# Transformer block: rotary attention, then a top-2 mixture of eight experts

A Trainium2 kernel in raw Bass, and a series of changes to it. Each change is traced through the code, then its result is given.

The kernel runs four batches of 1024 tokens through attention with 16 heads and then through eight experts with two chosen per token. For each batch `prep` normalises, builds q, k and `V`, and stores three bf16 parts of q and k to `qk_scr`; `exact` computes row maxima only when `exact_flag` is set, and `stack` loads the parts back as `Qs` and `Ks`. `attention` walks 32 steps: the tensor engine fills the two halves of `S`, the scalar engine writes `probs`, and the value matmuls accumulate in `OP`, with the experts of the batch before interleaved into the same steps. The sync engine issues all printed DMAs, among them the load of `X1` and the store out of `acc`. Each engine runs its own instruction stream, and semaphores with counts that grow with the batch number order the streams.

## The inputs

The reference program's inputs, by name, type and shape:

~~~text
L0_attn_x: float32 [4, 1024, 256]
L0_attn_Wq: float32 [256, 256]
L0_attn_bq: float32 [256]
L0_attn_Wk: float32 [256, 256]
L0_attn_bk: float32 [256]
L0_attn_Wv: float32 [256, 256]
L0_attn_bv: float32 [256]
L0_attn_Wo: float32 [256, 256]
L0_attn_bo: float32 [256]
L0_ffn_norm_weight: float32 [256]
L0_ffn_gate_weight: bfloat16 [8, 256]
L0_ffn_gate_bias: bfloat16 [8]
L0_ffn_mlp1_weight: bfloat16 [8, 512, 256]
L0_ffn_mlp1_bias: bfloat16 [8, 512]
L0_ffn_mlp2_weight: bfloat16 [8, 256, 256]
L0_ffn_mlp2_bias: bfloat16 [8, 256]
~~~

## The kernel

This version passes the check below. Parts that the changes do not touch are left out, as marked.

~~~python
from contextlib import ExitStack
import concourse.bass as bass
from concourse import mybir
FP32 = mybir.dt.float32
FP32R = mybir.dt.float32r
BF16 = mybir.dt.bfloat16
INT32 = mybir.dt.int32
ALU = mybir.AluOpType
ACT = mybir.ActivationFunctionType
AX_X = mybir.AxisListType.X
P = 128
B, L, E = 4, 1024, 256
H, HD = 16, 16
NE, TOPK, FI = 8, 2, 256
LIMIT, ALPHA, EPS = 7.0, 1.702, 1e-5
CT = E // P
TT = L // P
HG = 4
NG = H // HG
KT = L // P
STEPS = NG * KT
NCH = L // 512
SROWS = 6 * HD
MROWS = 2
VW = HD + 1
SCALE = HD ** -0.5
SAFE_SCORE = 30.0
Q_PARTS = (0, 0, 0, 1, 1, 2)
K_PARTS = (0, 1, 2, 0, 1, 0)
def block_kernel(nc, x, wqk, bqk, wv, bv, wo, nw, gate, gate_b, w1, b1, w2, b2, rope, ident_in, heads_in, rank_in,
                 out, safe_score=SAFE_SCORE):
    ctx = ExitStack()
    with ctx:
        def sb(name, shape, dt):
            return ctx.enter_context(nc.sbuf_tensor(name, shape, dt))
        def ps(name, shape, dt):
            return ctx.enter_context(nc.psum_tensor(name, shape, dt))
        def sem(name):
            return ctx.enter_context(nc.semaphore(name))
        def scratch(name, shape, dt):
            return nc.dram_tensor(name, shape, dt, kind="Internal").ap()
        qk_scr = scratch("qk_scr", (B, 2, 3, E, L), BF16)
        m_scr = scratch("m_scr", (B, MROWS, H, L), BF16)
        sum_scr = scratch("sum_scr", (B * NG, HG, L), FP32)
# ... lines 45 to 64 left out
        X = sb("X", [P, TT, E], FP32)
        X1 = sb("X1", [P, TT, E], FP32)
        xnT = sb("xnT", [P, CT, L], FP32)
        V = sb("V", [P, KT, H, VW], FP32)
# ... lines 69 to 71 left out
        O = sb("O", [P, NG, L], FP32)
# ... lines 73 to 94 left out
        scr16 = ffn[:, :].bitcast(BF16)
        parts = [scr16[:, i * 3 * L:(i + 1) * 3 * L].rearrange("p (a t) -> p a t", a=3) for i in (0, 1)]
        sq = scr16[:, 6 * L:7 * L]
        nf = scr16[:, 0:2 * L].rearrange("p (t c) -> p t c", c=E)
# ... lines 99 to 119 left out
        pick = sb("pick", [P, TT, NE], FP32)
        pickm = sb("pickm", [P, TT], FP32)
        oh1 = sb("oh1", [P, TT, NE], FP32)
        oh2 = sb("oh2", [P, TT, NE], FP32)
        lg2 = sb("lg2", [P, TT, NE], FP32)
        dtop = sb("dtop", [P, TT], FP32)
        etop = sb("etop", [P, TT], FP32)
        w_1 = sb("w_1", [P, TT], FP32)
        w_2 = sb("w_2", [P, TT], FP32)
        comb = sb("comb", [P, TT, NE], FP32)
        combh = sb("combh", [P, TT, NE], FP32)
        combT = ffn[0:NE, L:2 * L]
        S = ps("S", [P, 2, L], FP32)
        OP = ps("OP", [P, L], FP32)
        A = ps("A", [P, 512], FP32)
        BB = ps("BB", [P, 512], FP32)
        c_ld = sem("c_ld")
        passed = sem("passed")
        c_set = sem("c_set")
        x_ld = sem("x_ld")
        stat1, aggr1, var1_s, rstd1_s, xn_s = (sem(n) for n in ("stat1", "aggr1", "var1_s", "rstd1_s", "xn_s"))
        xt_mm, xnT_a, xnT_v = sem("xt_mm"), sem("xnT_a"), sem("xnT_v")
        qk_mm, qk_b, qk_sw, qk_sin, qk_cos, qk_rot = (sem(n) for n in ("qk_mm", "qk_b", "qk_sw", "qk_sin", "qk_cos", "qk_rot"))
        qk_p1, qk_sq, qk_r1, qk_p2, qk_p3 = (sem(n) for n in ("qk_p1", "qk_sq", "qk_r1", "qk_p2", "qk_p3"))
        scr_w = [sem("scr_w0"), sem("scr_w1")]
        nrm_mm, nrm_red, nsq_s, nsqa_s, bound_s, flag_s = (sem(n) for n in ("nrm_mm", "nrm_red", "nsq_s", "nsqa_s", "bound_s", "flag_s"))
        v_mm, v_done = sem("v_mm"), sem("v_done")
        ex_ld = [sem("ex_ld0"), sem("ex_ld1")]
        ex_mm, ex_red, ex_t = sem("ex_mm"), sem("ex_red"), sem("ex_t")
        m_set, m_w = sem("m_set"), sem("m_w")
        st_ld = [sem("st_ld0"), sem("st_ld1")]
        s_done, exp_done, av_done = sem("s_done"), sem("exp_done"), sem("av_done")
        o_ev, sum_w, sum_r, rec_s, rec_w, rec_r, on_s = (sem(n) for n in ("o_ev", "sum_w", "sum_r", "rec_s", "rec_w", "rec_r", "on_s"))
        x1_ld, y_mm, x1_s = sem("x1_ld"), sem("y_mm"), sem("x1_s")
        stat2, aggr2, var2_s, rstd2_s, xc_s = (sem(n) for n in ("stat2", "aggr2", "var2_s", "rstd2_s", "xc_s"))
        ss_s, ms_s, rrms_s, nf_s, nft_mm, nfT_a, nfT_v = (sem(n) for n in ("ss_s", "ms_s", "rrms_s", "nf_s", "nft_mm", "nfT_a", "nfT_v"))
        lg_mm, gating, dtop_s, etop_s, comb_s, ct_mm, combT_s, b2_mm, acc_s = (
            sem(n) for n in ("lg_mm", "gating", "dtop_s", "etop_s", "comb_s", "ct_mm", "combT_s", "b2_mm", "acc_s"))
        w1_ld = [sem("w1_ld0"), sem("w1_ld1")]
        w2_ld = [sem("w2_ld0"), sem("w2_ld1")]
        w2_s = sem("w2_s")
        m1_mm, g_s, l_s, th_s, t1_s, act_s, hi_s, lo_s, m2_mm, m2_ev = (
            sem(n) for n in ("m1_mm", "g_s", "l_s", "th_s", "t1_s", "act_s", "hi_s", "lo_s", "m2_mm", "m2_ev"))
        cb_s, fo_s, x2_s, out_w = sem("cb_s"), sem("fo_s"), sem("x2_s"), sem("out_w")
        CONST_LOADS = 15
        N_CONST_SET = 9
        M2 = STEPS
        x_v = x.rearrange("b (t p) c -> b p t c", p=P)
        out_v = out.rearrange("b (t p) c -> b p t c", p=P)
        block = ctx.enter_context(nc.Block())
        def wait_apart(engine, *waits):
            for signal, value in waits:
                engine.wait_ge(signal, value)
            engine.sem_inc(passed, 1)
        @block.sync
        def _(sp):
            for dst, src in (
                (wqk_sb[:, :, :], wqk.rearrange("(c p) n -> p c n", p=P)), (bqk_sb[:, :], bqk),
                (wv_sb[:, :, :], wv.rearrange("(c p) n -> p c n", p=P)), (bv_sb[:, :], bv[None, :].to_broadcast([P, E])),
                (wo_sb[:, :, :], wo.rearrange("g p n -> p g n")), (nw_sb[:, :], nw[None, :].to_broadcast([P, E])),
                (gate_sb[:, :, :], gate.rearrange("(c p) n -> p c n", p=P)),
                (gate_b_sb[:, :], gate_b[None, :].to_broadcast([P, NE])),
                (b1_sb[:, :, :, :], b1), (b2_sb[:, :], b2), (cos_sb[:, :], rope[0]), (sin_sb[:, :], rope[1]),
                (ident[:, :], ident_in), (rank[:, :], rank_in[None, :].to_broadcast([P, NE])),
            ):
                sp.dma_start(dst, src).then_inc(c_ld, 16)
            sp.dma_start(th_sb[0][:, 0:P], heads_in).then_inc(c_ld, 16)
            def load_x(b):
                sp.dma_start(X[:, :, :], x_v[b]).then_inc(x_ld, 16)
            def load_expert(fb, e):
                sp.dma_start(W1[:, e % 2, :, :], w1[e]).then_inc(w1_ld[e % 2], 16)
                sp.dma_start(W2b[:, e % 2, :, :], w2[e]).then_inc(w2_ld[e % 2], 16)
            def stack(b, g, slot, signal, shifts):
                for blk, (qp, kp) in enumerate(zip(Q_PARTS, K_PARTS)):
                    for t, dst, part in ((0, Qs, qp), (1, Ks, kp)):
                        src = qk_scr[b, t, part, HG * HD * g:HG * HD * (g + 1), :].rearrange("(j d) t -> d j t", d=HD)
                        sp.dma_start(dst[HD * blk:HD * (blk + 1), slot, :, :], src).then_inc(signal, 16)
                if shifts:
                    sp.dma_start(Qs[SROWS:SROWS + MROWS, slot, :, :], m_scr[b, :, HG * g:HG * (g + 1), :]).then_inc(signal, 16)
            def prep(b):
                for i in range(4):
                    sp.wait_ge(qk_p3, 4 * b + i + 1)
                    sp.dma_start(qk_scr[b, i // 2, :, P * (i % 2):P * (i % 2 + 1), :].rearrange("a p t -> p a t"),
                                 parts[i % 2]).then_inc(scr_w[i % 2], 16)
            def exact(b):
                wait_apart(sp, (scr_w[0], 32 * (b + 1)), (scr_w[1], 32 * (b + 1)), (flag_s, b + 1))
                flag = sp.value_load(exact_flag[0:1, bass.ds(b, 1)], min_val=0, max_val=1)
                with sp.If(flag > 0):
                    for g in range(NG):
                        if g >= 2:
                            sp.wait_ge(ex_mm, 128 * b + 32 * (g - 1))
                        stack(b, g, g % 2, ex_ld[g % 2], False)
                with sp.If(flag < 1):
                    sp.sem_inc(ex_ld[0], 384)
                    sp.sem_inc(ex_ld[1], 384)
                sp.wait_ge(m_set, 2 * (b + 1))
                sp.dma_start(m_scr[b].rearrange("r h t -> h r t"), Mt[:, :, :]).then_inc(m_w, 16)
                sp.wait_ge(m_w, 16 * (b + 1))
                stack(b, 0, 0, st_ld[0], True)
                stack(b, 1, 1, st_ld[1], True)
            def sums(b, g):
                G = NG * b + g
                sp.wait_ge(o_ev, G + 1)
                for j in range(HG):
                    sp.dma_start(sum_scr[G, j:j + 1, :], O[32 * j + HD:32 * j + HD + 1, g, :]).then_inc(sum_w, 16)
                sp.wait_ge(sum_w, 64 * (G + 1))
                sp.dma_start(sums_c[:, :], sum_scr[G].rearrange("h (j t) -> (h j) t", t=32)).then_inc(sum_r, 16)
                sp.wait_ge(rec_s, G + 1)
                sp.dma_start(rec_scr[G].rearrange("h (j t) -> (h j) t", t=32), rec_c[:, :]).then_inc(rec_w, 16)
                sp.wait_ge(rec_w, 16 * (G + 1))
                sp.wait_ge(on_s, G) if not (isinstance(G, int) and G == 0) else None
                for j in range(HG):
                    sp.dma_start(rec_b[32 * j:32 * (j + 1), :],
                                 rec_scr[G, j:j + 1, :].to_broadcast([32, L])).then_inc(rec_r, 16)
            def attention(b, fb):
                for s in range(STEPS):
                    g, kt = divmod(s, KT)
                    if fb is not None and s % 4 == 3 and s // 4 + 2 < NE:
                        e = s // 4
                        wait_apart(sp, (m1_mm, 64 * fb + 8 * (e + 1)))
                        sp.wait_ge(w2_s, NE * fb + e + 1)
                        load_expert(fb, e + 2)
                    if kt == KT - 1:
                        if g < 2:
                            sp.wait_ge(s_done, 128 * b + 32 * (g + 1))
                            stack(b, g + 2, g % 2, st_ld[g % 2], True)
                        sums(b, g)
            def experts_alone(fb):
                for e in range(NE - 2):
                    sp.wait_ge(m1_mm, 64 * fb + 8 * (e + 1))
                    sp.wait_ge(w2_s, NE * fb + e + 1)
                    load_expert(fb, e + 2)
            def store(fb):
                sp.wait_ge(x2_s, 2 * (fb + 1))
                sp.dma_start(out_v[fb], acc[:, :, :]).then_inc(out_w, 16)
            def load_x1(b):
                sp.dma_start(X1[:, :, :], x_v[b]).then_inc(x1_ld, 16)
            load_x(0)
            prep(0)
            exact(0)
            sp.wait_ge(xn_s, TT)
            load_x(1)
            load_x1(0)
            load_expert(0, 0)
            load_expert(0, 1)
            attention(0, None)
            with sp.Fori(1, B) as b:
                prep(b)
                exact(b)
                sp.wait_ge(xn_s, TT * (b + 1))
                sp.dma_start(X[:, :, :], x_v[bass.ds((b + 1) % B, 1)].rearrange("o p t c -> (o p) t c")).then_inc(x_ld, 16)
                attention(b, b - 1)
                store(b - 1)
                sp.wait_ge(x2_s, 2 * b)
                load_x1(b)
                load_expert(b, 0)
                load_expert(b, 1)
            experts_alone(B - 1)
            store(B - 1)
            sp.wait_ge(out_w, 16 * B)
            sp.wait_ge(x_ld, 16 * (B + 1))
        @block.tensor
        def _(pe):
            mm = nc.tensor.matmul
            def prep(b):
                if not isinstance(b, int):
                    pe.wait_ge(exp_done, 128 * b)
                for c in range(CT):
                    for t in range(TT):
                        if c == 0:
                            pe.wait_ge(xn_s, TT * b + t + 1)
# ... lines 291 to 294 left out
                for i in range(4):
# ... lines 296 to 302 left out
                    if i >= 1:
                        norms(b, i - 1)
                for hf in range(2):
                    pe.wait_ge(qk_b, 4 * b + 3 + hf)
                    for t in range(4):
                        for c in range(CT):
                            last = mm(S[:, hf, E * t:E * (t + 1)], xnT[:, c, P * (4 * hf + t):P * (4 * hf + t + 1)],
                                      wv_sb[:, c, :], start=c == 0, stop=c == CT - 1)
                    last.then_inc(v_mm, 1)
                    if hf == 0:
                        norms(b, 3)
            def norms(b, i):
                pe.wait_ge(qk_sq, 4 * b + i + 1)
                if i >= 1:
                    pe.wait_ge(nrm_red, 8 * b + 2 * i)
                mm(A[:, :], same_head[:, :], sq[:, 0:512], start=True, stop=True)
                mm(BB[:, :], same_head[:, :], sq[:, 512:1024], start=True, stop=True).then_inc(nrm_mm, 1)
            def exact(b):
                wait_apart(pe, (v_done, 2 * (b + 1)), (flag_s, b + 1))
                flag = pe.value_load(exact_flag[0:1, bass.ds(b, 1)], min_val=0, max_val=1)
                with pe.If(flag > 0):
                    for g in range(NG):
                        pe.wait_ge(ex_ld[g % 2], 384 * b + 192 * (g // 2 + 1))
                        for j in range(HG):
                            for t in range(TT):
                                i = 32 * g + 8 * j + t
                                if i >= 2:
                                    pe.wait_ge(ex_red, 128 * b + i - 1)
                                for n in range(NCH):
                                    last = mm(S[:, i % 2, 512 * n:512 * (n + 1)],
                                              Qs[0:SROWS, g % 2, j, P * t:P * (t + 1)],
                                              Ks[0:SROWS, g % 2, j, 512 * n:512 * (n + 1)], start=True, stop=True)
                                last.then_inc(ex_mm, 1)
                    pe.wait_ge(ex_red, 128 * (b + 1))
                    for t in range(TT):
                        last = nc.tensor.transpose(S[0:H, 0, P * t:P * (t + 1)], mx[:, t, :], ident[:, :])
                    last.then_inc(ex_t, 1)
                with pe.If(flag < 1):
                    pe.sem_inc(ex_mm, 128)
                    pe.sem_inc(ex_t, 1)
                pe.wait_ge(m_set, 2 * (b + 1))
            def post(b):
                pe.wait_ge(on_s, NG * (b + 1))
                for hf in range(2):
                    for t in range(4):
                        tok = P * (4 * hf + t)
                        for g in range(NG):
                            last = mm(S[:, hf, E * t:E * (t + 1)], O[:, g, tok:tok + P], wo_sb[:, g, :],
                                      start=g == 0, stop=g == NG - 1)
                    last.then_inc(y_mm, 1)
                for c, bank in ((0, A), (1, BB)):
                    for t in range(TT):
                        if c == 0:
                            pe.wait_ge(nf_s, TT * b + t + 1)
                        last = nc.tensor.transpose(bank[:, :].bitcast(BF16)[:, P * t:P * (t + 1)],
                                                   nf[:, t, P * c:P * (c + 1)], identb[:, :])
                    last.then_inc(nft_mm, 1)
                pe.wait_ge(nfT_a, b + 1)
                pe.wait_ge(nfT_v, b + 1)
                for t in range(TT):
                    for c in range(CT):
                        last = mm(OP[:, NE * t:NE * (t + 1)], nfT[:, c, P * t:P * (t + 1)], gate_sb[:, c, :],
                                  start=c == 0, stop=c == CT - 1)
                last.then_inc(lg_mm, 1)
                pe.wait_ge(comb_s, 3 * (b + 1))
                for t in range(TT):
                    last = nc.tensor.transpose(OP[0:NE, P * t:P * (t + 1)], comb[:, t, :], ident[:, :])
                last.then_inc(ct_mm, 1)
                pe.wait_ge(combT_s, b + 1)
                for hf in range(2):
                    for t in range(4):
                        tok = P * (4 * hf + t)
                        last = mm(S[:, hf, E * t:E * (t + 1)], combT[:, tok:tok + P], b2f[:, :], start=True, stop=True)
                    last.then_inc(b2_mm, 1)
            def scores(b, s, j):
                g, kt = divmod(s, KT)
                if j == 0 and kt == 0:
                    pe.wait_ge(st_ld[g % 2], 416 * b + 208 * (g // 2 + 1))
                if 4 * s + j >= 2:
                    pe.wait_ge(exp_done, 128 * b + 4 * s + j - 1)
                elif not isinstance(b, int):
                    pe.wait_ge(acc_s, 2 * b - 1 + j)
                for n in range(NCH):
                    last = mm(S[:, j % 2, 512 * n:512 * (n + 1)], Ks[0:SROWS + MROWS, g % 2, j, P * kt:P * (kt + 1)],
                              Qs[0:SROWS + MROWS, g % 2, j, 512 * n:512 * (n + 1)], start=True, stop=True)
                last.then_inc(s_done, 1)
            def values(b, s, n):
                g, kt = divmod(s, KT)
                if n == 0:
                    pe.wait_ge(exp_done, 128 * b + 4 * (s + 1))
                    if kt == 0 and not (isinstance(b, int) and b == 0 and g == 0):
                        pe.wait_ge(o_ev, NG * b + g)
                for j in range(HG):
                    last = mm(OP[32 * j:32 * j + VW, 512 * n:512 * (n + 1)], V[:, kt, HG * g + j, :],
                              probs[:, s % 2, j, 512 * n:512 * (n + 1)], start=kt == 0, stop=kt == KT - 1)
                if n == NCH - 1:
                    last.then_inc(av_done, 1)
            def expert_up(fb, s):
                u, it = divmod(s, 2)
                e, n = divmod(u, NCH)
                if n == 0 and it == 0:
                    pe.wait_ge(w1_ld[e % 2], 16 * (4 * fb + e // 2 + 1))
                if s >= 3:
                    pe.wait_ge(m2_ev, 2 * (M2 * fb + s - 2))
                for gl, bank in ((0, A), (1, BB)):
                    if gl and s >= 1:
                        pe.wait_ge(l_s, STEPS * fb + s)
                    if not gl and 1 <= s < 3:
                        pe.wait_ge(g_s, STEPS * fb + s)
                    for c in range(CT):
                        last = mm(bank[:, :], W1[:, e % 2, c, FI * gl + P * it:FI * gl + P * (it + 1)],
                                  nfT[:, c, 512 * n:512 * (n + 1)], start=c == 0, stop=c == CT - 1)
                    last.then_inc(m1_mm, 1)
            def expert_down(fb, s):
                if s < 2:
# ... lines 418 to 423 left out
                if s < STEPS:
                    pe.wait_ge(g_s, STEPS * fb + s + 1)
                else:
                    pe.wait_ge(m2_ev, 2 * (M2 * fb + s - 2))
                for q in range(2):
# ... lines 429 to 436 left out
            def attention(b, fb):
                for j in range(HG):
                    scores(b, 0, j)
                for s in range(STEPS):
                    for j in range(HG):
                        if s + 1 < STEPS:
                            scores(b, s + 1, j)
                        if j == 0 and fb is not None:
                            expert_up(fb, s)
                        if j == 1:
                            values(b, s, 0)
                        if j == 2 and fb is not None:
                            expert_down(fb, s)
                        if j == 3:
                            values(b, s, 1)
                if fb is not None:
                    expert_down(fb, STEPS)
                    expert_down(fb, STEPS + 1)
            pe.wait_ge(c_ld, 16 * (CONST_LOADS))
            pe.wait_ge(c_set, N_CONST_SET)
            prep(0)
# ... lines 458 to 469 left out
        @block.scalar
        def _(act):
            def prep(b):
                act.wait_ge(xt_mm, 2 * b + 1)
                nc.scalar.copy(xnT[:, 0, :], S[:, 0, :]).then_inc(xnT_a, 1)
                def biased(i):
                    act.wait_ge(qk_mm, 4 * b + i + 1)
                    if i >= 2:
                        act.wait_ge(qk_sw, 4 * b + i - 1)
                        act.wait_ge(qk_cos, 4 * b + i - 1)
                    nc.scalar.activation(qb[i % 2], S[:, i % 2, :], ACT.Identity, bias=bqk_sb[:, i:i + 1]).then_inc(qk_b, 1)
                biased(0)
                for i in range(4):
                    if i < 3:
                        biased(i + 1)
                    act.wait_ge(qk_rot, 4 * b + i + 1)
                    if i >= 2:
                        act.wait_ge(scr_w[i % 2], 32 * b + 16)
                    nc.scalar.copy(parts[i % 2][:, 0, :], rot[i % 2]).then_inc(qk_p1, 1)
                    if i >= 1:
                        act.wait_ge(nrm_mm, 4 * b + i)
                    nc.scalar.activation(sq, rot[i % 2], ACT.Square).then_inc(qk_sq, 1)
                    act.wait_ge(qk_r1, 4 * b + i + 1)
                    nc.scalar.copy(parts[i % 2][:, 1, :], sw[i % 2]).then_inc(qk_p2, 1)
            def post(b):
                for t in range(TT):
                    act.wait_ge(xc_s, TT * b + t + 1)
                    if not (isinstance(b, int) and b == 0 and t == 0):
                        act.wait_ge(ss_s, TT * b + t)
                    nc.scalar.activation(sqs[:, :], xc[:, t, :], ACT.Square, accum_out=ss[:, t:t + 1]).then_inc(ss_s, 1)
                act.wait_ge(nft_mm, 2 * b + 1)
                nc.scalar.copy(nfT[:, 0, :], A[:, :].bitcast(BF16)).then_inc(nfT_a, 1)
                act.wait_ge(dtop_s, b + 1)
                nc.scalar.activation(etop[:, :], dtop[:, :], ACT.Exp).then_inc(etop_s, 1)
            def exps(b, s, j):
                act.wait_ge(s_done, 128 * b + 4 * s + j + 1)
                if j == 0 and s >= 2:
                    act.wait_ge(av_done, STEPS * b + s - 1)
                nc.scalar.activation(probs[:, s % 2, j, :], S[:, j % 2, :], ACT.Exp, scale=SCALE).then_inc(exp_done, 1)
            def tanh(fb, s):
                act.wait_ge(g_s, STEPS * fb + s + 1)
                if s >= 2:
                    act.wait_ge(act_s, STEPS * fb + s - 1)
                nc.scalar.activation(th_sb[s % 2], g_sb[s % 2], ACT.Tanh, scale=ALPHA / 2).then_inc(th_s, 1)
            def attention(b, fb):
                for j in range(HG):
                    exps(b, 0, j)
                for s in range(STEPS):
                    if s + 1 < STEPS:
                        exps(b, s + 1, 0)
                        exps(b, s + 1, 1)
                    if fb is not None:
                        tanh(fb, s)
                    if s + 1 < STEPS:
                        exps(b, s + 1, 2)
                        exps(b, s + 1, 3)
            act.wait_ge(c_ld, 16 * (CONST_LOADS))
            prep(0)
            attention(0, None)
            with act.Fori(1, B) as b:
                prep(b)
                post(b - 1)
# ... lines 532 to 536 left out
        def _(pool):
            def prep(b):
                pool.wait_ge(var1_s, b + 1)
                nc.gpsimd.tensor_tensor(rstd1[:, :], var1[:, :], half_pow[:, :], ALU.pow).then_inc(rstd1_s, 1)
                for i in range(4):
                    pool.wait_ge(qk_b, 4 * b + i + 1)
                    if i >= 2:
                        pool.wait_ge(qk_r1, 4 * b + i - 1)
                        pool.wait_ge(qk_sq, 4 * b + i - 1)
                    nc.gpsimd.tensor_tensor(rot[i % 2], qb[i % 2], cos_sb[:, :], ALU.mult).then_inc(qk_cos, 1)
                wait_apart(pool, (nsq_s, b + 1))
                nc.gpsimd.partition_all_reduce(nsqa[:, :], nsq2[:, :], P, bass.bass_isa.ReduceOp.max).then_inc(nsqa_s, 1)
            def normalise(b, g):
                G = NG * b + g
                pool.wait_ge(rec_r, 64 * (G + 1))
                nc.gpsimd.tensor_tensor(O[:, g, :], O[:, g, :], rec_b[:, :], ALU.mult).then_inc(on_s, 1)
            def post(b):
                pool.wait_ge(var2_s, b + 1)
                nc.gpsimd.tensor_tensor(rstd2[:, :], var2[:, :], half_pow[:, :], ALU.pow).then_inc(rstd2_s, 1)
                pool.wait_ge(ms_s, b + 1)
                nc.gpsimd.tensor_tensor(rrms[:, :], ms[:, :], half_pow[:, :], ALU.pow).then_inc(rrms_s, 1)
            def convert(fb, e):
                wait_apart(pool, (w2_ld[e % 2], 16 * (4 * fb + e // 2 + 1)), *[(m2_mm, M2 * fb + 4 * (e - 1))][:e // 2])
                nc.gpsimd.tensor_copy(W2[:, e % 2, :, :], W2b[:, e % 2, :, :]).then_inc(w2_s, 1)
            def low(fb, s):
                u, it = divmod(s, 2)
                if u >= 2:
                    pool.wait_ge(m2_mm, M2 * fb + 2 * (u - 1))
                pool.wait_ge(hi_s, STEPS * fb + s + 1)
                nc.gpsimd.tensor_tensor(act_lo[:, u % 2, it, :], act_sb[s % 2], act_hi[:, u % 2, it, :].bitcast(FP32),
                                        ALU.subtract).then_inc(lo_s, 1)
            def experts(b, fb):
                for s in range(STEPS):
                    if fb is not None:
                        if s == 0:
                            convert(fb, 0)
                            convert(fb, 1)
                        low(fb, s)
                        if s % 4 == 1 and s >= 5 and s // 4 + 1 < NE:
                            convert(fb, s // 4 + 1)
                    if b is not None and s >= KT and s % KT == 5:
                        normalise(b, s // KT - 1)
                if b is not None:
                    normalise(b, NG - 1)
            pool.wait_ge(c_ld, 16 * (CONST_LOADS))
            pool.wait_ge(c_set, N_CONST_SET)
            prep(0)
            experts(0, None)
            with pool.Fori(1, B) as b:
                prep(b)
                post(b - 1)
                experts(b, b - 1)
            post(B - 1)
            experts(None, B - 1)
        @block.vector
        def _(dve):
            v = nc.vector
            def norm_stats(src, st, mv, var, stat_s, aggr_s, var_s, b):
                for t in range(TT):
                    v.bn_stats(st[:, t, :], src[:, t, :]).then_inc(stat_s, 1)
                for t in range(TT):
                    wait_apart(dve, (stat_s, TT * b + t + 1))
                    v.bn_aggr(mv[:, t, :], st[:, t, :]).then_inc(aggr_s, 1)
                dve.wait_ge(aggr_s, TT * (b + 1))
                v.tensor_scalar(var[:, :], mv[:, :, 1], EPS, None, ALU.add).then_inc(var_s, 1)
            def prep(b):
                dve.wait_ge(x_ld, 16 * (b + 1))
                norm_stats(X, st1, mv1, var1, stat1, aggr1, var1_s, b)
                dve.wait_ge(rstd1_s, b + 1)
                if not isinstance(b, int):
                    dve.wait_ge(av_done, STEPS * b)
                for t in range(TT):
# ... lines 609 to 612 left out
                def r1(i):
                    dve.wait_ge(qk_p1, 4 * b + i + 1)
                    v.tensor_tensor(sw[i % 2], rot[i % 2], parts[i % 2][:, 0, :], ALU.subtract).then_inc(qk_r1, 1)
                def p3(i):
                    dve.wait_ge(qk_p2, 4 * b + i + 1)
                    v.tensor_tensor(parts[i % 2][:, 2, :], sw[i % 2], parts[i % 2][:, 1, :], ALU.subtract).then_inc(qk_p3, 1)
                def longest(i):
                    dve.wait_ge(nrm_mm, 4 * b + i + 1)
                    t, hf = divmod(i, 2)
                    v.reduce_max(nsq[:, t, 2 * hf:2 * hf + 1], A[:, :], AX_X).then_inc(nrm_red, 1)
                    v.reduce_max(nsq[:, t, 2 * hf + 1:2 * hf + 2], BB[:, :], AX_X).then_inc(nrm_red, 1)
                swap = [r ^ 1 for r in range(32)]
                for i in range(4):
# ... lines 626 to 641 left out
                v.reduce_max(nsq2[:, :], nsq[:, :, :], AX_X).then_inc(nsq_s, 1)
                for hf in range(2):
                    dve.wait_ge(v_mm, 2 * b + hf + 1)
                    v.tensor_tensor(V[:, 4 * hf:4 * hf + 4, :, 0:HD],
                                    S[:, hf, :].rearrange("p (t h d) -> p t h d", t=4, h=H),
                                    bv_sb[:, :].rearrange("p (h d) -> p h d", h=H)[:, None, :, :].to_broadcast([P, 4, H, HD]),
                                    ALU.add).then_inc(v_done, 1)
                dve.wait_ge(nsqa_s, b + 1)
                v.tensor_tensor(bound[:, :], nsqa[:, 0:1], nsqa[:, 1:2], ALU.mult).then_inc(bound_s, 1)
                dve.wait_ge(bound_s, b + 1)
                v.tensor_scalar(exact_flag[:, bass.ds(b, 1)], bound[:, :], (safe_score / SCALE) ** 2 / 1.05 if safe_score > 0 else -1.0,
                                None, ALU.is_gt).then_inc(flag_s, 1)
            def exact(b):
                wait_apart(dve, (flag_s, b + 1), *([] if isinstance(b, int) else [(m_w, 16 * b)]))
                flag = dve.value_load(exact_flag[0:1, bass.ds(b, 1)], min_val=0, max_val=1)
                with dve.If(flag > 0):
                    for i in range(128):
                        dve.wait_ge(ex_mm, 128 * b + i + 1)
                        v.reduce_max(mx[:, i % 8, i // 8:i // 8 + 1], S[:, i % 2, :], AX_X).then_inc(ex_red, 1)
                    dve.wait_ge(ex_t, b + 1)
                    v.tensor_scalar(Mt[:, 0, :], S[0:H, 0, :], -1.0, None, ALU.mult).then_inc(m_set, 1)
                    dve.wait_ge(m_set, 2 * b + 1)
                    v.scalar_tensor_tensor(Mt[:, 1, :], S[0:H, 0, :], -1.0, Mt[:, 0, :], ALU.mult, ALU.subtract).then_inc(m_set, 1)
                with dve.If(flag < 1):
                    v.memset(Mt[:, :, :], 0.0).then_inc(m_set, 1)
                    dve.sem_inc(m_set, 1)
                    dve.sem_inc(ex_red, 128)
            def post(b):
                dve.wait_ge(x1_ld, 16 * (b + 1))
                for hf in range(2):
                    dve.wait_ge(y_mm, 2 * b + hf + 1)
                    xh = X1[:, 4 * hf:4 * hf + 4, :].rearrange("p t c -> p (t c)")
                    v.tensor_tensor(xh, S[:, hf, :], xh, ALU.add).then_inc(x1_s, 1)
                dve.wait_ge(x1_s, 2 * (b + 1))
                norm_stats(X1, st2, mv2, var2, stat2, aggr2, var2_s, b)
                dve.wait_ge(rstd2_s, b + 1)
                for t in range(TT):
                    v.tensor_scalar(xc[:, t, :], X1[:, t, :], mv2[:, t, 0:1], rstd2[:, t:t + 1],
                                    ALU.subtract, ALU.mult).then_inc(xc_s, 1)
                dve.wait_ge(ss_s, TT * (b + 1))
                v.tensor_scalar(ms[:, :], ss[:, :], 1.0 / E, EPS, ALU.mult, ALU.add).then_inc(ms_s, 1)
                if not isinstance(b, int):
                    for k in range(2):
                        dve.wait_ge(scr_w[k], 32 * (b + 2))
                dve.wait_ge(rrms_s, b + 1)
                for t in range(TT):
                    v.scalar_tensor_tensor(nf[:, t, :], xc[:, t, :], rrms[:, t:t + 1], nw_sb[:, :],
                                           ALU.mult, ALU.mult).then_inc(nf_s, 1)
                dve.wait_ge(nft_mm, 2 * b + 2)
                v.tensor_copy(nfT[:, 1, :], BB[:, :].bitcast(BF16)).then_inc(nfT_v, 1)
                steps = [0]
                def link(ins):
                    steps[0] += 1
                    ins.then_inc(gating, 1)
                    dve.wait_ge(gating, GATING * b + steps[0])
                def over_experts(a):
                    return a[:, :, None].to_broadcast([P, TT, NE])
                def first_of(onehot, logits, top):
                    link(v.reduce_max(top[:, :], logits, AX_X))
                    link(v.tensor_tensor(pick[:, :, :], logits, over_experts(top), ALU.is_equal))
                    link(v.tensor_tensor(pick[:, :, :], pick[:, :, :], rank[:, None, :].to_broadcast([P, TT, NE]), ALU.mult))
                    link(v.reduce_max(pickm[:, :], pick[:, :, :], AX_X))
                    link(v.tensor_tensor(onehot[:, :, :], pick[:, :, :], over_experts(pickm), ALU.is_equal))
                GATING = 18
# ... lines 706 to 710 left out
                link(v.scalar_tensor_tensor(lg2[:, :, :], oh1[:, :, :], -3.0e38, lgt[:, :, :], ALU.mult, ALU.add))
                first_of(oh2, lg2[:, :, :], top2)
                v.tensor_tensor(dtop[:, :], top2[:, :], top1[:, :], ALU.subtract).then_inc(dtop_s, 1)
                dve.wait_ge(etop_s, b + 1)
                link(v.tensor_scalar(w_2[:, :], etop[:, :], 1.0, None, ALU.add))
                link(v.reciprocal(w_1[:, :], w_2[:, :]))
                link(v.tensor_tensor(w_2[:, :], w_1[:, :], etop[:, :], ALU.mult))
                link(v.tensor_tensor(oh1[:, :, :], oh1[:, :, :], over_experts(w_1), ALU.mult))
                link(v.tensor_tensor(oh2[:, :, :], oh2[:, :, :], over_experts(w_2), ALU.mult))
                assert steps[0] == GATING
                v.tensor_tensor(comb[:, :, :], oh1[:, :, :], oh2[:, :, :], ALU.add).then_inc(comb_s, 1)
                dve.wait_ge(comb_s, 3 * b + 1)
                v.tensor_scalar(combh[:, :, :], comb[:, :, :], 0.5, None, ALU.mult).then_inc(comb_s, 2)
                dve.wait_ge(ct_mm, b + 1)
                v.tensor_copy(combT, OP[0:NE, :]).then_inc(combT_s, 1)
                for hf in range(2):
                    dve.wait_ge(b2_mm, 2 * b + hf + 1)
                    if not (isinstance(b, int) and b == 0) and hf == 0:
                        dve.wait_ge(out_w, 16 * b)
                    v.tensor_copy(acc[:, 4 * hf:4 * hf + 4, :].rearrange("p t c -> p (t c)"), S[:, hf, :]).then_inc(acc_s, 1)
            def output_out(b, g):
                G = NG * b + g
                dve.wait_ge(av_done, STEPS * b + KT * (g + 1))
                v.tensor_copy(O[:, g, :], OP[:, :]).then_inc(o_ev, 1)
            def reciprocals(b, g):
                G = NG * b + g
                dve.wait_ge(sum_r, 16 * (G + 1))
                v.reciprocal(rec_c[:, :], sums_c[:, :]).then_inc(rec_s, 1)
            def up_out(fb, s):
                u, it = divmod(s, 2)
                e = u // NCH
                n = STEPS * fb + s
                dve.wait_ge(m1_mm, 2 * n + 1)
                if s >= 2:
                    dve.wait_ge(act_s, n - 1)
                v.tensor_scalar(g_sb[s % 2], A[:, :], b1f[:, e, 0, it:it + 1], LIMIT, ALU.add, ALU.min).then_inc(g_s, 1)
                dve.wait_ge(m1_mm, 2 * n + 2)
                v.tensor_scalar(l_sb[s % 2], BB[:, :], b1f[:, e, 1, it:it + 1], 1.0 - LIMIT, ALU.add, ALU.max).then_inc(l_s, 1)
            def down_out(fb, s):
# ... lines 750 to 755 left out
                if s == 2:
                    dve.wait_ge(acc_s, 2 * (fb + 1))
                else:
                    dve.wait_ge(m2_ev, 2 * m)
                for q in range(2):
# ... lines 761 to 763 left out
            def activation(fb, s):
                u, it = divmod(s, 2)
                n = STEPS * fb + s
                dve.wait_ge(th_s, n + 1)
                v.scalar_tensor_tensor(th_sb[s % 2], th_sb[s % 2], 1.0, g_sb[s % 2], ALU.add, ALU.mult).then_inc(t1_s, 1)
                dve.wait_ge(t1_s, n + 1)
                dve.wait_ge(l_s, n + 1)
                if s >= 2:
                    dve.wait_ge(lo_s, n - 1)
                v.scalar_tensor_tensor(act_sb[s % 2], l_sb[s % 2], 1.0 + LIMIT, th_sb[s % 2], ALU.min, ALU.mult).then_inc(act_s, 1)
                dve.wait_ge(act_s, n + 1)
                if u >= 2:
                    dve.wait_ge(m2_mm, M2 * fb + 2 * (u - 1))
                v.tensor_copy(act_hi[:, u % 2, it, :], act_sb[s % 2]).then_inc(hi_s, 1)
            def attention(b, fb):
                for s in range(STEPS):
                    g, kt = divmod(s, KT)
                    if kt == 0 and g:
                        output_out(b, g - 1)
                    if fb is not None:
                        up_out(fb, s)
                        down_out(fb, s)
                        activation(fb, s)
                    if kt == 3 and g:
                        reciprocals(b, g - 1)
                output_out(b, NG - 1)
                if fb is not None:
                    down_out(fb, STEPS)
                    down_out(fb, STEPS + 1)
                    final(fb)
                reciprocals(b, NG - 1)
            def final(fb):
# ... lines 796 to 803 left out
                dve.wait_ge(fo_s, fb + 1)
                for hf in range(2):
                    r = slice(L * hf, L * (hf + 1))
                    v.tensor_tensor(accv[:, r], x1v[:, r], cb[:, r], ALU.add).then_inc(x2_s, 1)
            v.memset(half_pow[:, :], -0.5).then_inc(c_set, 1)
            v.memset(V[:, :, :, HD:VW], 1.0).then_inc(c_set, 1)
            v.memset(Ks[SROWS:SROWS + MROWS, :, :, :], 1.0).then_inc(c_set, 1)
            v.memset(OP[:, :], 0.0).then_inc(c_set, 1)
            dve.wait_ge(c_ld, 16 * (CONST_LOADS))
            v.tensor_copy(identb[:, :], ident[:, :]).then_inc(c_set, 1)
            v.tensor_copy(same_head[:, :], th_sb[0][:, 0:P]).then_inc(c_set, 1)
# ... lines 815 to 858 left out
def constants(np):
    inv = (1.0 / np.float32(10000.0) ** (np.arange(0, HD, 2, dtype=np.float32) / np.float32(HD))).astype(np.float32)
    ang = (np.arange(L, dtype=np.float32)[:, None] * inv[None, :]).astype(np.float32)
    ang = np.tile(np.repeat(ang, 2, axis=1).T, (P // HD, 1))
# ... lines 863 to 870 left out
def kernel(**inputs):
# ... lines 872 to 876 left out
    for name, a in {**layouts(_np, inputs), **constants(_np)}.items():
        a = _np.ascontiguousarray(a)
        arrays[f"in_{name}"] = a
        args[name] = nc.dram_tensor(f"in_{name}", a.shape, mybir.dt.from_np(a.dtype), kind="ExternalInput").ap()
    args["out"] = nc.dram_tensor("out_0", (B, L, E), FP32, kind="ExternalOutput").ap()
# ... lines 882 to 885 left out
~~~

## The check

Each version is built for the chip and then run in the instruction-level simulator with its race detector on. The run must end, and the outputs must be finite and agree with the reference within bounds. A version can fail by a data race (a PSUM bank conflict among them), a semaphore race, a deadlock, NaN or inf, wrong values, a read of memory that it has not written, or a refusal by the build. The simulator fills memory that was never written with NaN and refuses most reads of bytes that still belong to an earlier tile.

## Change 1, to the kernel above

~~~diff
--- before.py
+++ after.py
@@ -170,7 +170,7 @@
         def wait_apart(engine, *waits):
             for signal, value in waits:
                 engine.wait_ge(signal, value)
-            engine.sem_inc(passed, 1)
+                engine.sem_inc(passed, 1)
         @block.sync
         def _(sp):
             for dst, src in (
@@ -270,7 +270,7 @@
                 sp.dma_start(X[:, :, :], x_v[bass.ds((b + 1) % B, 1)].rearrange("o p t c -> (o p) t c")).then_inc(x_ld, 16)
                 attention(b, b - 1)
                 store(b - 1)
-                sp.wait_ge(x2_s, 2 * b)
+                wait_apart(sp, (x2_s, 2 * b), (out_w, 16 * b))
                 load_x1(b)
                 load_expert(b, 0)
                 load_expert(b, 1)
~~~

The change makes `wait_apart` increment `passed` after every wait, and before `load_x1` in the sync engine's loop it waits on both `x2_s` and `out_w` through `wait_apart`. Two things are to be checked: whether the stores already issued bring `out_w` to `16 * b` at that point, and whether no wait depends on the value of `passed`.

`store(fb)` issues one DMA with `.then_inc(out_w, 16)`. The loop is `sp.Fori(1, B)`, and pass b calls `store(b - 1)` on the line above the new wait. Passes 1 to b have therefore issued stores 0 to b - 1, which is b stores and 16 * b: 16 in pass 1, 48 in pass 3. The other target, `x2_s` at 2 * b, is the value `store(b - 1)` has just waited for, so it is already met. An issued store needs nothing that the sync engine issues later, so the wait ends when the data has landed and closes no circle.

`wait_apart` runs `for signal, value in waits`, and the increment of `passed` now stands inside that loop. Its printed callers hand it `scr_w`, `flag_s`, `m1_mm`, `v_done`, `nsq_s`, `w2_ld`, `m2_mm`, `stat_s`, `m_w`, `x2_s` and `out_w`, each counted by its own producers, and no printed wait names `passed`. The sync engine's `exact` now adds three to `passed` instead of one, while its three waits compare the same counters with the same targets in the same order.

Verdict: it passes the check.

Result: the version passed the check.

## Change 2, to the kernel above

~~~diff
--- before.py
+++ after.py
@@ -134,14 +134,13 @@
         A = ps("A", [P, 512], FP32)
         BB = ps("BB", [P, 512], FP32)
         c_ld = sem("c_ld")
-        passed = sem("passed")
         c_set = sem("c_set")
         x_ld = sem("x_ld")
         stat1, aggr1, var1_s, rstd1_s, xn_s = (sem(n) for n in ("stat1", "aggr1", "var1_s", "rstd1_s", "xn_s"))
         xt_mm, xnT_a, xnT_v = sem("xt_mm"), sem("xnT_a"), sem("xnT_v")
         qk_mm, qk_b, qk_sw, qk_sin, qk_cos, qk_rot = (sem(n) for n in ("qk_mm", "qk_b", "qk_sw", "qk_sin", "qk_cos", "qk_rot"))
         qk_p1, qk_sq, qk_r1, qk_p2, qk_p3 = (sem(n) for n in ("qk_p1", "qk_sq", "qk_r1", "qk_p2", "qk_p3"))
-        scr_w = [sem("scr_w0"), sem("scr_w1")]
+        scr_w = sem("scr_w")
         nrm_mm, nrm_red, nsq_s, nsqa_s, bound_s, flag_s = (sem(n) for n in ("nrm_mm", "nrm_red", "nsq_s", "nsqa_s", "bound_s", "flag_s"))
         v_mm, v_done = sem("v_mm"), sem("v_done")
         ex_ld = [sem("ex_ld0"), sem("ex_ld1")]
@@ -168,9 +167,10 @@
         out_v = out.rearrange("b (t p) c -> b p t c", p=P)
         block = ctx.enter_context(nc.Block())
         def wait_apart(engine, *waits):
+            waits = [(signal, value if isinstance(value, int) else engine.snap(value)) for signal, value in waits]
+            engine.wait_ge(c_ld, 16 * CONST_LOADS)
             for signal, value in waits:
                 engine.wait_ge(signal, value)
-            engine.sem_inc(passed, 1)
         @block.sync
         def _(sp):
             for dst, src in (
@@ -200,9 +200,9 @@
                 for i in range(4):
                     sp.wait_ge(qk_p3, 4 * b + i + 1)
                     sp.dma_start(qk_scr[b, i // 2, :, P * (i % 2):P * (i % 2 + 1), :].rearrange("a p t -> p a t"),
-                                 parts[i % 2]).then_inc(scr_w[i % 2], 16)
+                                 parts[i % 2]).then_inc(scr_w, 16)
             def exact(b):
-                wait_apart(sp, (scr_w[0], 32 * (b + 1)), (scr_w[1], 32 * (b + 1)), (flag_s, b + 1))
+                wait_apart(sp, (scr_w, 64 * (b + 1)), (flag_s, b + 1))
                 flag = sp.value_load(exact_flag[0:1, bass.ds(b, 1)], min_val=0, max_val=1)
                 with sp.If(flag > 0):
                     for g in range(NG):
@@ -236,7 +236,7 @@
                     g, kt = divmod(s, KT)
                     if fb is not None and s % 4 == 3 and s // 4 + 2 < NE:
                         e = s // 4
-                        wait_apart(sp, (m1_mm, 64 * fb + 8 * (e + 1)))
+                        sp.wait_ge(m1_mm, 64 * fb + 8 * (e + 1))
                         sp.wait_ge(w2_s, NE * fb + e + 1)
                         load_expert(fb, e + 2)
                     if kt == KT - 1:
@@ -378,10 +378,9 @@
                 g, kt = divmod(s, KT)
                 if j == 0 and kt == 0:
                     pe.wait_ge(st_ld[g % 2], 416 * b + 208 * (g // 2 + 1))
-                if 4 * s + j >= 2:
-                    pe.wait_ge(exp_done, 128 * b + 4 * s + j - 1)
-                elif not isinstance(b, int):
-                    pe.wait_ge(acc_s, 2 * b - 1 + j)
+                if not (isinstance(b, int) and b == 0 and 4 * s + j < 2):
+                    if 4 * s + j >= 2:
+                        pe.wait_ge(exp_done, 128 * b + 4 * s + j - 1)
                 for n in range(NCH):
                     last = mm(S[:, j % 2, 512 * n:512 * (n + 1)], Ks[0:SROWS + MROWS, g % 2, j, P * kt:P * (kt + 1)],
                               Qs[0:SROWS + MROWS, g % 2, j, 512 * n:512 * (n + 1)], start=True, stop=True)
@@ -484,7 +483,7 @@
                         biased(i + 1)
                     act.wait_ge(qk_rot, 4 * b + i + 1)
                     if i >= 2:
-                        act.wait_ge(scr_w[i % 2], 32 * b + 16)
+                        act.wait_ge(scr_w, 64 * b + 16 * (i - 1))
                     nc.scalar.copy(parts[i % 2][:, 0, :], rot[i % 2]).then_inc(qk_p1, 1)
                     if i >= 1:
                         act.wait_ge(nrm_mm, 4 * b + i)
@@ -680,9 +679,6 @@
                                     ALU.subtract, ALU.mult).then_inc(xc_s, 1)
                 dve.wait_ge(ss_s, TT * (b + 1))
                 v.tensor_scalar(ms[:, :], ss[:, :], 1.0 / E, EPS, ALU.mult, ALU.add).then_inc(ms_s, 1)
-                if not isinstance(b, int):
-                    for k in range(2):
-                        dve.wait_ge(scr_w[k], 32 * (b + 2))
                 dve.wait_ge(rrms_s, b + 1)
                 for t in range(TT):
                     v.scalar_tensor_tensor(nf[:, t, :], xc[:, t, :], rrms[:, t:t + 1], nw_sb[:, :],
~~~

The change merges the two `scr_w` semaphores, rewrites `wait_apart` with snapped values and a `c_ld` wait instead of `passed`, and drops the `acc_s` wait in `scores` and the `scr_w` waits before `nf`. Two things are to be checked: whether each `scr_w` value awaited proves that the store out of that `parts` buffer has finished, and whether `scores` overwrites `S` only after the `acc` copies read it.

The sync engine's `prep` issues four stores a batch, store i out of `parts[i % 2]`, and each now adds 16 to the single `scr_w`. Between stores it waits only for `qk_p3`. In `prep(0)` the scalar engine, before refilling `parts[0]` at i = 2, waits for `64 * b + 16 * (i - 1)`, which is 16. Store 1 needs `qk_p3` at 2, which follows the `qk_p2` that the scalar engine gives at i = 1, ahead of that wait. Stores 0 and 1 can thus be in flight together.

The Trainium skill, "DMA: Bandwidth & Descriptors", says each participating engine adds 1 and that two DMAs in flight on one semaphore can pass such a wait early. Eight engines done with both stores make 16 while the other eight still read `parts[0]` for store 0. The value 16 does not prove that store 0 has finished, and the copy into `parts[0][:, 0, :]` may overwrite what is being stored.

A second risk is in `scores`: in later batches the only wait it makes before its first two writes of `S` is the one on `st_ld`, which counts loads, not the copies into `acc`. That occurs inside `Fori`; `prep(0)` runs before the loop, so the semaphore fault is met first.

Verdict: it fails with a semaphore race.

Result: the version failed with a semaphore race.

~~~text
SemaphoreRace: Activation (I-5222) waits for semaphore $122 scr_w >= 16, which can be met by SP (I-69) (incremented it to 16) and also by SP (I-71) (incremented it to 32): on hardware the wait may pass after either.
~~~

## Change 3, to the kernel above

~~~diff
--- before.py
+++ after.py
@@ -270,7 +270,7 @@
                 sp.dma_start(X[:, :, :], x_v[bass.ds((b + 1) % B, 1)].rearrange("o p t c -> (o p) t c")).then_inc(x_ld, 16)
                 attention(b, b - 1)
                 store(b - 1)
-                sp.wait_ge(x2_s, 2 * b)
+                wait_apart(sp, (x2_s, 2 * b), (out_w, 16 * b))
                 load_x1(b)
                 load_expert(b, 0)
                 load_expert(b, 1)
@@ -725,8 +725,6 @@
                 v.tensor_copy(combT, OP[0:NE, :]).then_inc(combT_s, 1)
                 for hf in range(2):
                     dve.wait_ge(b2_mm, 2 * b + hf + 1)
-                    if not (isinstance(b, int) and b == 0) and hf == 0:
-                        dve.wait_ge(out_w, 16 * b)
                     v.tensor_copy(acc[:, 4 * hf:4 * hf + 4, :].rearrange("p t c -> p (t c)"), S[:, hf, :]).then_inc(acc_s, 1)
             def output_out(b, g):
                 G = NG * b + g
~~~

The change moves the wait on `out_w` from the vector engine, before the copies into `acc`, to the sync engine, before `load_x1`, where `wait_apart` pairs it with `x2_s`. Two things are to be checked: whether the `x1_ld` wait in `post` orders the copies into `acc` after the previous `store` has read it, and whether stores already issued bring `out_w` to `16 * b`.

`store(b - 1)` is the DMA that reads `acc`, with `.then_inc(out_w, 16)`. In pass b the sync engine issues it, then waits through `wait_apart` for `x2_s` and for `out_w` at 16 * b, and only then issues `load_x1(b)`. A DMA's full 16 is reached when all its data has landed, so `acc` has been read before that load exists. On the vector engine `post(b)` starts with `dve.wait_ge(x1_ld, 16 * (b + 1))`. `load_x1(0)` gives the first 16 and each pass one more, so this target includes the load of pass b. The copies into `acc` stand further down in the same `post(b)`, hence after the read. For batch 0 there is no earlier store.

At the new wait, passes 1 to b have each issued one store, `store(0)` to `store(b - 1)`: b times 16 is exactly 16 * b. `store(b - 1)` itself waited for `x2_s` at 2 * b, so the first of the paired targets is already met. The issued store depends on nothing behind the wait in the sync engine's stream, and the wait is released by its completion.

Verdict: it passes the check.

Result: the version passed the check.

## Change 4, on top of change 1

~~~diff
--- before.py
+++ after.py
@@ -24,7 +24,7 @@
 MROWS = 2
 VW = HD + 1
 SCALE = HD ** -0.5
-SAFE_SCORE = 30.0
+SAFE_SCORE = 60.0
 Q_PARTS = (0, 0, 0, 1, 1, 2)
 K_PARTS = (0, 1, 2, 0, 1, 0)
 def block_kernel(nc, x, wqk, bqk, wv, bv, wo, nw, gate, gate_b, w1, b1, w2, b2, rope, ident_in, heads_in, rank_in,
@@ -725,8 +725,6 @@
                 v.tensor_copy(combT, OP[0:NE, :]).then_inc(combT_s, 1)
                 for hf in range(2):
                     dve.wait_ge(b2_mm, 2 * b + hf + 1)
-                    if not (isinstance(b, int) and b == 0) and hf == 0:
-                        dve.wait_ge(out_w, 16 * b)
                     v.tensor_copy(acc[:, 4 * hf:4 * hf + 4, :].rearrange("p t c -> p (t c)"), S[:, hf, :]).then_inc(acc_s, 1)
             def output_out(b, g):
                 G = NG * b + g
~~~

The change raises `SAFE_SCORE` from 30 to 60, which raises the threshold for `exact_flag`, and removes the vector engine's `out_w` wait before the copies into `acc`. Two things are to be checked: whether `probs` and their sums stay finite and accurate for unshifted scores up to the new bound, and whether the `x1_ld` wait orders the copies into `acc` after `store` has read it.

`bound` is the largest squared q norm times the largest squared k norm, so its root bounds every raw score. The flag stays 0 up to `(safe_score / SCALE) ** 2 / 1.05`; with `SCALE` 0.25 that is 57600 / 1.05. The raw score is then below 240 and the scaled one below 60, the 5 % covering the rounding of the bf16 `sq`. With the flag at 0, `Mt` is zero and `probs` lies between e^-60, about 9e-27, and e^60, about 1.1e26. Sums of 1024 such terms accumulate in the FP32 `OP` and lie between 9e-24 and 1.2e29, far inside the FP32 range of 1e-38 to 3e38, as do their reciprocals. A common factor cancels in the quotient, so relative accuracy is kept.

In the version it starts from, the sync engine waits for `out_w` at 16 * b before `load_x1(b)`, after b stores of 16 each. `post(b)` begins with `dve.wait_ge(x1_ld, 16 * (b + 1))`, which needs that load. The copies into `acc` come later in `post(b)`, so `store(b - 1)` has finished reading `acc` before they write.

Verdict: it passes the check.

Result: the version passed the check.
